# A change to a kernel

A Trainium2 kernel in Tile for eight cores. Each change is traced through the code before it is run; then its result is given, and at the end why.

## The inputs

From the reference program:

~~~python
kernel_name = 'mk_vit_tower_d1_tok_img1024_r4_b50127'
~~~

The reference program's inputs, by name, type and shape, before any split over the cores:

~~~text
x: bfloat16 [64, 3, 96, 96]
L0_tok_W: bfloat16 [256, 768]
L0_tok_b: bfloat16 [256]
L0_tok_class_token: bfloat16 [1, 1, 256]
L0_tok_pos_embedding: bfloat16 [1, 37, 256]
L0_attn_Wq: bfloat16 [256, 256]
L0_attn_bq: bfloat16 [256]
L0_attn_Wk: bfloat16 [256, 256]
L0_attn_bk: bfloat16 [256]
L0_attn_Wv: bfloat16 [256, 256]
L0_attn_bv: bfloat16 [256]
L0_attn_Wo: bfloat16 [256, 256]
L0_attn_bo: bfloat16 [256]
L0_attn_R: bfloat16 [16, 16]
L0_ffn_rms_w: bfloat16 [256]
L0_ffn_gate_w: bfloat16 [8, 256]
L0_ffn_W1: bfloat16 [8, 256, 1024]
L0_ffn_b1: bfloat16 [8, 1024]
L0_ffn_W2: bfloat16 [8, 1024, 256]
L0_ffn_b2: bfloat16 [8, 256]
~~~

## The kernel

This version passes the check below.

~~~python
import numpy as np
import ml_dtypes
import concourse.bass as bass
from concourse import mybir
from concourse.libnrt import ArmIdentity, get_dma_mask_from_physical
F32 = mybir.dt.float32
FR = mybir.dt.float32r
BF = mybir.dt.bfloat16
F16 = mybir.dt.float16
I32 = mybir.dt.int32
ALU = mybir.AluOpType
ACT = mybir.ActivationFunctionType
AX = mybir.AxisListType
ENG = mybir.EngineType
PSUM = bass.MemoryType.PSUM
NB = 8
S = 38
T = NB * S
GR = [(0, 3), (3, 3), (6, 2)]
E = 8
CAP = 296
def input_shard_spec():
    return {"x": (("core_a", "core_b", "hbm"), None, None, None)}
def _consts():
    bf = ml_dtypes.bfloat16
    i = np.arange(128)
    c1 = np.eye(128, dtype=np.float32).astype(bf)
    c = np.zeros((128, 4 * 128), np.float32)
    c[:, 0:128] = (i[:, None] // 16) == (i[None, :] // 16)
    c[:, 128:256] = i[:, None] < i[None, :]
    for t in range(114):
        n = t % S
        if n < 37:
            c[n, 256 + t] = 1
            c[37, 256 + t] = n > 0
            c[38, 256 + t] = n == 0
    c[0:16, 384:512] = np.arange(16)[:, None] == (i[None, :] % 16)
    f = np.zeros((128, 168), np.float32)
    for t in range(114):
        f[t, t // S] = (t % S) < 37
        f[t, 3] = (t % S) < 37
    f[:, 4] = 1e-5
    f[:, 5] = 1e-11
    f[:, 6] = 1e-8
    f[:, 7] = i
    f[:, 8] = i + 128
    f[:, 9] = i + 256
    for g, (_, nb) in enumerate(GR):
        f[:, 10 + g] = np.where((i < nb * S) & (i % S < 37), -1e20, 1e20)
    f[:, 16:144] = np.eye(128)
    f[:, 144:168] = np.arange(24) % 8 != 0
    iota = np.broadcast_to(np.arange(CAP, dtype=np.float16), (128, CAP)).copy()
    return c1, c.astype(bf), f, iota
def kernel(tc, ins, outs):
    nc = tc.nc
    out = outs[0]
    c1_d, c2_d, cf_d, io_d = _consts()
    c1_d = nc.inline_tensor(c1_d, name="c1_c")
    c2_d = nc.inline_tensor(c2_d, name="c2_c")
    cf_d = nc.inline_tensor(cf_d, name="cf_c")
    io_d = nc.inline_tensor(io_d, name="io_c")
    V, A, P, G = nc.vector, nc.scalar, nc.tensor, nc.gpsimd
    SP = nc.sync
    from contextlib import ExitStack
    st = ExitStack()
    with st:
        sb = st.enter_context(tc.tile_pool(name="sb", bufs=1))
        wk = st.enter_context(tc.tile_pool(name="wk", bufs=3))
        x = ins["x"]
        xsb = [sb.tile([72, 16 * 96], BF, name=f"x{g}", tag="x3", bufs=6) for g in range(2)]
        wt_sb = sb.tile([128, 2, 768], BF, name="wt_sb", tag="x3", bufs=6)
        wa = {n: sb.tile([128, 2, 256], BF, name=f"w{n}_sb") for n in "qkvo"}
        idt = sb.tile([128, 128], BF, name="idt")
        c2 = sb.tile([128, 512], BF, name="c2")
        cf = sb.tile([128, 168], F32, name="cf")
        iota = sb.tile([128, CAP], F16, name="iota")
        p39 = sb.tile([128, 256], BF, name="p39")
        b6 = sb.tile([6, 128], BF, name="b6")
        rms8 = sb.tile([8, 256], BF, name="rms8")
        r16 = sb.tile([16, 16], BF, name="r16")
        rows = sb.tile([128, 2, 256], BF, name="rows")
        gw = sb.tile([8, 256], BF, name="gw")
        b2 = sb.tile([128, 256], BF, name="b2")
        ohT = sb.tile([128, T], BF, name="ohT")
        b1 = sb.tile([128, 1024], BF, name="b1")
        w1 = [sb.tile([128, 2, 1024], BF, name=f"w1_{e}") for e in range(E)]
        w2 = [sb.tile([128, 8, 256], BF, name=f"w2_{e}") for e in range(E)]
        wz = sb.tile([128, 256], BF, name="wz")
        for t in (wz, p39, rows, b2):
            V.memset(t[:], 0.0)
        def ldx(g):
            SP.dma_start(out=xsb[g][:], in_=x[4 * g:4 * g + 4].rearrange("b c (gh ph) w -> (b c gh) (ph w)", ph=16))
        def ldw(eng, n):
            eng.dma_start(out=wa[n][:], in_=ins[f"L0_attn_W{n}"][:, :].rearrange("(t p) k -> p t k", p=128))
        A.dma_start(out=idt[:], in_=c1_d[:, :])
        ldx(0)
        ldx(1)
        A.dma_start(out=wt_sb[:], in_=ins["L0_tok_W"][:, :].rearrange("(t p) k -> p t k", p=128))
        A.preload_act_table_set("natural_log_exp_and_others")
        SP.dma_start(out=c2[:], in_=c2_d[:, :])
        ldw(SP, "k")
        SP.dma_start(out=p39[0:37, :], in_=ins["L0_tok_pos_embedding"][0])
        ldw(SP, "q")
        SP.dma_start(out=cf[:], in_=cf_d[:, :])
        ldw(SP, "v")
        ldw(SP, "o")
        G.dma_start(out=p39[37:38, :], in_=ins["L0_tok_b"][:].unsqueeze(0))
        G.dma_start(out=p39[38:39, :], in_=ins["L0_tok_class_token"][0])
        G.dma_start(out=b6[0:2, :], in_=ins["L0_attn_bq"][:].rearrange("(t p) -> t p", p=128))
        G.dma_start(out=b6[2:4, :], in_=ins["L0_attn_bk"][:].rearrange("(t p) -> t p", p=128))
        G.dma_start(out=r16[:], in_=ins["L0_attn_R"][:, :])
        G.dma_start(out=b6[4:6, :], in_=ins["L0_ffn_rms_w"][:].rearrange("(t p) -> t p", p=128))
        pt = sb.tile([128, 2, 3, T], BF, name="pt")
        ptz = pt[:].rearrange("p h c (b s) -> p (h c b) s", s=S)
        V.memset(ptz[:, :, 0:1], 0.0)
        V.memset(ptz[:, :, 37:38], 0.0)
        ones = sb.tile([128, 128], BF, name="ones")
        V.memset(ones[:], 1.0)
        onesf = sb.tile([128, 8], F32, name="onesf")
        V.memset(onesf[:], 1.0)
        G.dma_start(out=rows[0:1, 0, :], in_=ins["L0_attn_bv"][:].unsqueeze(0))
        G.dma_start(out=rows[0:1, 1, :], in_=ins["L0_attn_bo"][:].unsqueeze(0))
        G.dma_start(out=gw[:], in_=ins["L0_ffn_gate_w"][:, :])
        G.dma_start(out=rms8[:], in_=ins["L0_ffn_rms_w"][:].unsqueeze(0).to_broadcast([8, 256]))
        G.dma_start(out=iota[:], in_=io_d[:, :])
        G.dma_start(out=b2[0:8, :], in_=ins["L0_ffn_b2"][:, :])
        G.memset(b1[:], 0.0)
        G.dma_start(out=b1[0:8, :], in_=ins["L0_ffn_b1"][:, :])
        for e in range(E):
            SP.dma_start(out=w1[e][:], in_=ins["L0_ffn_W1"][e].rearrange("(t p) f -> p t f", p=128))
            SP.dma_start(out=w2[e][:], in_=ins["L0_ffn_W2"][e].rearrange("(t p) d -> p t d", p=128))
        idb = idt[:]
        blk = c2[:, 0:128]
        tri = c2[:, 128:256]
        e39 = c2[:, 256:384]
        rep = c2[0:16, 384:512]
        idf = cf[:, 16:144]
        bdn = sb.tile([128, 128], FR, name="bdn")
        bd1 = sb.tile([128, 128], FR, name="bd1")
        idr = sb.tile([128, 128], FR, name="idr")
        xh = sb.tile([128, 3, 256], BF, name="xh")
        G.tensor_scalar(bdn[:], blk, -1.0 / 32.0, None, op0=ALU.mult)
        G.tensor_copy(bd1[:], blk)
        G.memset(xh[96:128, 0:2, :], 0.0)
        G.memset(xh[64:128, 2, :], 0.0)
        G.tensor_copy(idr[:], idf)
        h2 = sb.tile([128, 3, 256], F32, name="h2")
        G.memset(h2[96:128, 0:2, :], 0.0)
        G.memset(h2[64:128, 2, :], 0.0)
        psF = st.enter_context(tc.tile_pool(name="psF", bufs=1, space=PSUM))
        psA_cm = tc.tile_pool(name="psA", bufs=4, space=PSUM)
        psA = psA_cm.__enter__()
        def bank(shape, dt=F32):
            return psA.tile(shape, dt, tag="b", name="bank")
        hp0 = psF.tile([128, 256], F32, tag="f0", name="hp0")
        hp1 = psF.tile([128, 256], F32, tag="f1", name="hp1")
        hp2 = psF.tile([128, 256], F32, tag="f3", name="hp2")
        fill = psF.tile([128, 512], F32, tag="f2", name="fill")
        hps = [hp0[:], hp1[:], hp2[:]]
        def warm(n, n_=256):
            for _ in range(n):
                P.matmul(fill[:, 0:n_], wz[:, 0:128], wz[:, 0:n_], start=True, stop=True)
        warm(13)
        def pad(n, n_=256):
            for _ in range(n):
                tc.keep_in_program_order(P.matmul(fill[:, 256:256 + n_], wz[:, 0:128], wz[:, 0:n_], start=True, stop=True))
        wtT = sb.tile([128, 6, 256], BF, name="wtT", tag="x3", bufs=6)
        def xpose(g):
            xp = sb.tile([72, 6, 16, 16], BF, name=f"xp{g}", tag="x3", bufs=6)
            xv = xsb[g][:].rearrange("p (ph gw pw) -> p gw ph pw", ph=16, gw=6)
            tc.keep_in_program_order(V.tensor_copy(xp[:, 0:3], xv[:, 0:3]))
            tc.keep_in_program_order(V.tensor_copy(xp[:, 3:6], xv[:, 3:6]))
            return xp
        def xturn(g, xp):
            for hh in range(2):
                tp = bank([128, 6, 72], BF)
                for gwi in range(6):
                    P.transpose(tp[:, gwi, :], xp[:, gwi, hh * 8:(hh + 1) * 8, :].rearrange("p a b -> p (a b)"), idb[0:72, 0:72])
                src = tp[:].rearrange("p gw (b c gh) -> p c b gh gw", b=4, c=3)
                dst = pt[:, hh].rearrange("p c (b s) -> p c b s", s=S)[:, :, 4 * g:4 * g + 4, 1:37].rearrange(
                    "p c b (gh gw) -> p c b gh gw", gh=6)
                for c in range(3):
                    if c == 1:
                        tc.keep_in_program_order(V.tensor_copy(dst[:, c], src[:, c]))
                    else:
                        A.copy(dst[:, c], src[:, c])
        def wpose(h):
            tp = bank([128, 3, 256], BF)
            for k in range(3):
                for t in range(2):
                    P.transpose(tp[:, k, t * 128:(t + 1) * 128], wt_sb[:, t, (h * 3 + k) * 128:(h * 3 + k + 1) * 128], idb)
            if h == 0:
                V.tensor_copy(wtT[:, h * 3:h * 3 + 3, :], tp[:])
            else:
                A.copy(wtT[:, h * 3:h * 3 + 3, :], tp[:])
        for g, (b0, nb) in enumerate(GR):
            P.matmul(hps[g][0:nb * S, :], e39[:, 0:nb * S], p39[:], start=True, stop=False)
        xps = [xpose(0), xpose(1)]
        xturn(0, xps[0])
        pad(2)
        xturn(1, xps[1])
        wpose(0)
        wpose(1)
        wT = {}
        def apose(n, eng):
            wT[n] = sb.tile([128, 2, 256], FR, name=f"wT{n}")
            tp = bank([128, 2, 256], BF)
            for k in range(2):
                for t in range(2):
                    P.transpose(tp[:, k, t * 128:(t + 1) * 128], wa[n][:, t, k * 128:(k + 1) * 128], idb)
            if eng is A:
                A.copy(wT[n][:], tp[:])
            else:
                V.tensor_copy(wT[n][:], tp[:])
        apose("k", A)
        apose("q", V)
        apose("v", A)
        apose("o", A)
        mp = bank([128, 6], BF)
        P.transpose(mp[:], b6[:], idb[0:6, 0:6])
        bqk = sb.tile([128, 6], F32, name="bqk")
        A.copy(bqk[:], mp[:])
        rp = bank([128, 128])
        P.matmul(rp[:].rearrange("p (h d) -> p h d", h=8), rep, r16[:].unsqueeze(1).to_broadcast([16, 8, 16]), start=True, stop=True)
        rps = sb.tile([128, 128], F32, name="rps")
        A.activation(rps[:], rp[:], ACT.Copy, scale=0.25)
        bdr = sb.tile([128, 128], FR, name="bdr")
        G.tensor_tensor(bdr[:], rps[:], blk, op=ALU.mult)
        xlT = sb.tile([128, 2, T], FR, name="xlT")
        for g, (b0, nb) in enumerate(GR):
            m, t0 = nb * S, b0 * S
            hp = hps[g]
            for hh in range(2):
                for c in range(3):
                    P.matmul(hp[0:m, :], pt[:, hh, c, t0:t0 + m], wtT[:, c * 2 + hh, :], start=False, stop=(hh == 1 and c == 2))
        pad(8)
        xls, mvs, rss = [], [], []
        def pin(i):
            tc.keep_in_program_order(i)
        def ln_stats(g):
            m = GR[g][1] * S
            s6 = wk.tile([128, 6], F32, name="l16")
            mv = wk.tile([128, 2], F32, name="l1mv")
            rs = wk.tile([128, 1], F32, name="rs")
            pin(V.bn_stats(s6[0:m, :], hps[g][0:m, :]))
            pin(V.bn_aggr(mv[0:m, :], s6[0:m, :]))
            pin(A.activation(rs[0:m], mv[0:m, 1:2], ACT.Ln, bias=cf[0:m, 4:5]))
            pin(A.activation(rs[0:m], rs[0:m], ACT.Exp, scale=-0.5))
            mvs.append(mv)
            rss.append(rs)
        def ln_norm(g):
            m = GR[g][1] * S
            xl = wk.tile([128, 256], F32, name="xl")
            pin(V.tensor_scalar(xl[0:m, :], hps[g][0:m, :], mvs[g][0:m, 0:1], rss[g][0:m, 0:1], op0=ALU.subtract, op1=ALU.mult))
            xls.append(xl)
        ln_stats(0)
        ln_stats(1)
        ln_norm(0)
        ln_stats(2)
        ln_norm(1)
        ln_norm(2)
        gc = sb.tile([8, 256], F32, name="gc")
        gm = sb.tile([8, 1], F32, name="gm")
        pin(G.tensor_tensor(gc[:], gw[:], rms8[:], op=ALU.mult))
        pin(V.tensor_reduce(gm[:], gc[:], axis=AX.X, op=ALU.add))
        pin(G.tensor_scalar(gm[:], gm[:], 1.0 / 256, None, op0=ALU.mult))
        pin(G.tensor_scalar(gc[:], gc[:], gm[:, 0:1], None, op0=ALU.subtract))
        for g, (b0, nb) in enumerate(GR):
            m, t0 = nb * S, b0 * S
            tp = bank([128, 2, 128])
            if g:
                pad(4)
            for k in range(2):
                P.transpose(tp[:, k, 0:m], xls[g][0:m, k * 128:(k + 1) * 128], idf[0:m, 0:m])
            if g == 1:
                V.tensor_copy(xlT[:, :, t0:t0 + m], tp[:, :, 0:m])
            else:
                A.copy(xlT[:, :, t0:t0 + m], tp[:, :, 0:m])
        qk = {}
        def proj(n, bi):
            raw = sb.tile([128, 2, T], FR, name=f"{n}T", tag="q", bufs=4)
            sq = sb.tile([128, 2, T], FR, name=f"{n}sq", tag="q", bufs=4)
            for o in range(2):
                pq = bank([128, T])
                for k in range(2):
                    P.matmul(pq[:], wT[n][:, k, o * 128:(o + 1) * 128], xlT[:, k, :], start=(k == 0), stop=(k == 1))
                A.activation(sq[:, o, :], pq[:], ACT.Square, bias=bqk[:, bi + o:bi + o + 1])
                (pin if n == "k" else id)(V.tensor_scalar(raw[:, o, :], pq[:], bqk[:, bi + o:bi + o + 1], None, op0=ALU.add))
            qk[n] = (raw, sq)
        kp = sb.tile([128, 3, 256], FR, name="kp")
        vs = sb.tile([128, 3, 256], F32, name="vs")
        vx = sb.tile([128, 3, 4, 256], FR, name="vx", tag="v12")
        qp = sb.tile([128, 2, T], FR, name="qp")
        zb = sb.tile([128, 2, T], F32, name="zb")
        pad(2)
        proj("k", 2)
        pad(1)
        for g, (b0, nb) in enumerate(GR):
            m, t0 = nb * S, b0 * S
            vv = bank([128, 256])
            P.matmul(vv[0:m, :], ones[:, 0:m], rows[:, 0, :], start=True, stop=False)
            for k in range(2):
                P.matmul(vv[0:m, :], xlT[:, k, t0:t0 + m], wT["v"][:, k, :], start=False, stop=(k == 1))
            A.copy(vs[0:m, g, :], vv[0:m, :])
            for b in range(nb):
                (G if (g, b) in ((0, 2), (1, 2)) else V).tensor_scalar(vx[0:m, g, b, :], vs[0:m, g, :], cf[0:m, b:b + 1], None, op0=ALU.mult)
        for g, (b0, nb) in enumerate(GR):
            m, t0 = nb * S, b0 * S
            kk = bank([128, 256])
            for o in range(2):
                P.matmul(kk[0:m, o * 128:(o + 1) * 128], qk["k"][0][:, o, t0:t0 + m], bdr[:], start=True, stop=False)
                P.matmul(kk[0:m, o * 128:(o + 1) * 128], qk["k"][1][:, o, t0:t0 + m], bdn[:], start=False, stop=True)
            A.activation(kp[0:m, g, :], kk[0:m, :], ACT.Exp)
        proj("q", 0)
        pad(2)
        for o in range(2):
            pq = bank([128, T])
            P.matmul(pq[:], bdr[:], qk["q"][0][:, o, :], start=True, stop=False)
            P.matmul(pq[:], bdn[:], qk["q"][1][:, o, :], start=False, stop=True)
            A.activation(qp[:, o, :], pq[:], ACT.Exp)
        oT = sb.tile([128, 2, T], FR, name="oT")
        kvb = sb.tile([128, 2, NB, 128], FR, name="kvb", tag="t8", bufs=2)
        pks = {}
        for g, (b0, nb) in enumerate(GR):
            m = nb * S
            for o in range(2):
                pk = bank([128, nb, 128])
                P.matmul(pk[:], kp[0:m, g, o * 128:(o + 1) * 128], vx[0:m, g, 0:nb, o * 128:(o + 1) * 128], start=True, stop=True)
                V.tensor_tensor(kvb[:, o, b0:b0 + nb, :], pk[:], blk.unsqueeze(1).to_broadcast([128, nb, 128]), op=ALU.mult)
            if g == 0:
                for o in range(2):
                    pd = bank([128, T])
                    P.matmul(pd[:], bd1[:], qp[:, o, :], start=True, stop=True)
                    A.activation(zb[:, o, :], pd[:], ACT.Ln, bias=cf[:, 6:7])
                    A.activation(zb[:, o, :], zb[:, o, :], ACT.Exp, scale=-1.0)
            if g == 1:
                gp = bank([128, 2, 8])
                for k in range(2):
                    P.transpose(gp[:, k, :], gc[:, k * 128:(k + 1) * 128], idf[0:8, 0:8])
                bp = bank([128, 8, 8], BF)
                for j in range(8):
                    P.transpose(bp[:, j, :], b1[0:8, j * 128:(j + 1) * 128], idb[0:8, 0:8])
                b1T = sb.tile([128, 8, 8], F32, name="b1T")
                A.copy(b1T[:], bp[:])
                gT = sb.tile([128, 2, 8], F32, name="gT")
                A.copy(gT[:], gp[:])
        for g, (b0, nb) in enumerate(GR):
            tc.keep_in_program_order(P.matmul(hps[g][0:nb * S, :], ones[:, 0:nb * S], rows[:, 1, :], start=False, stop=False, skip_group_check=True))
        pad(4)
        for g, (b0, nb) in enumerate(GR):
            m, t0 = nb * S, b0 * S
            if g:
                pad(3)
            po = bank([128, 2, 128])
            for o in range(2):
                for b in range(nb):
                    P.matmul(po[:, o, b * S:(b + 1) * S], kvb[:, o, b0 + b, :], qp[:, o, (b0 + b) * S:(b0 + b + 1) * S], start=True, stop=True)
            V.tensor_tensor(oT[:, :, t0:t0 + m], po[:, :, 0:m], zb[:, :, t0:t0 + m], op=ALU.mult)
        for g, (b0, nb) in enumerate(GR):
            m, t0 = nb * S, b0 * S
            for o in range(2):
                P.matmul(hps[g][0:m, :], oT[:, o, t0:t0 + m], wT["o"][:, o, :], start=False, stop=(o == 1), skip_group_check=True)
        lg = bank([128, 3, 9])
        mx = sb.tile([128, 3], F32, name="mx")
        eq = sb.tile([128, 3, 8], F32, name="eq")
        ohb = sb.tile([128, 3, 128], BF, name="ohb")
        G.memset(ohb[:], 0.0)
        oh9 = sb.tile([128, 3, 9], BF, name="oh9")
        ohi, ohx = oh9[:, :, 1:9], oh9[:, :, 0:8]
        G.memset(oh9[:], 0.0)
        sc = sb.tile([128, 3], F32, name="sc")
        G.memset(sc[:], 0.0)
        P.matmul(lg[:, :, 8], idf, cf[:, 10:13], start=True, stop=True)
        for g, (b0, nb) in enumerate(GR):
            m = nb * S
            A.copy(h2[0:m, g, :], hps[g][0:m, :])
            tp = bank([128, 2, 128])
            for k in range(2):
                P.transpose(tp[:, k, :], h2[:, g, k * 128:(k + 1) * 128], idf)
            xT = wk.tile([128, 2, 128], F32, name="xT")
            if g == 0:
                V.tensor_copy(xT[:], tp[:])
            else:
                A.copy(xT[:], tp[:])
            for k in range(2):
                P.matmul(lg[:, g, 0:8], xT[:, k, :], gT[:, k, :], start=(k == 0), stop=(k == 1))
        for g, (b0, nb) in enumerate(GR):
            m = nb * S
            s6 = wk.tile([128, 6], F32, name="l26")
            mv = wk.tile([128, 2], F32, name="l2mv")
            V.bn_stats(s6[0:m, :], hps[g][0:m, :])
            V.bn_aggr(mv[0:m, :], s6[0:m, :])
            A.activation(sc[0:m, g:g + 1], mv[0:m, 1:2], ACT.Ln, bias=cf[0:m, 5:6], scale=1.0 + 1e-6)
            A.activation(sc[0:m, g:g + 1], sc[0:m, g:g + 1], ACT.Exp, scale=-0.5)
            if g == 0:
                mv0 = mv
            else:
                nms = wk.tile([128, 1], F32, name="nms")
                G.tensor_scalar(nms[0:m], mv[0:m, 0:1], sc[0:m, g:g + 1], -1.0, op0=ALU.mult, op1=ALU.mult)
                A.activation(xh[0:m, g, :], hps[g][0:m, :], ACT.Identity, scale=sc[0:m, g:g + 1], bias=nms[0:m, 0:1])
        tc.keep_in_program_order(G.tensor_scalar(xh[0:114, 0, :], h2[0:114, 0, :], mv0[0:114, 0:1], sc[0:114, 0:1], op0=ALU.subtract, op1=ALU.mult))
        every = sb.tile([128, 3, 8, 256], BF, name="every", tag="v12")
        tc.keep_in_program_order(G.memset(every[:], 0.0))
        pad(12)
        tc.keep_in_program_order(V.tensor_reduce(mx[:], lg[:], axis=AX.X, op=ALU.max))
        V.tensor_tensor(eq[:], lg[:, :, 0:8], mx[:].unsqueeze(2).to_broadcast([128, 3, 8]), op=ALU.is_ge)
        for g in range(3):
            V.tensor_tensor_scan(oh9[:, g, 1:9], onesf[:], eq[:, g, :], 0.0, op0=ALU.mult, op1=ALU.max)
        V.tensor_tensor(ohb[:, :, 0:8], ohi, ohx, op=ALU.subtract)
        cnt = bank([128, 8])
        for g in range(3):
            P.matmul(cnt[:], ones[:], ohb[:, g, 0:8], start=(g == 0), stop=(g == 2))
        cum = bank([128, 4, 8])
        for g in range(3):
            for g2 in range(3):
                P.matmul(cum[:, g, :], ones[:], ohi[:, g2, :] if g2 < g else ohx[:, g2, :], start=(g2 == 0), stop=False)
            P.matmul(cum[:, g, :], tri, ohb[:, g, 0:8], start=False, stop=True)
        for g2 in range(3):
            P.matmul(cum[:, 3, :], ones[:], ohx[:, g2, :], start=(g2 == 0), stop=(g2 == 2))
        pad(6)
        regs = sb.tile([128, 16], I32, name="regs")
        V.tensor_scalar(regs[:, 0:8], cnt[:], 1.0, None, op0=ALU.max)
        _, cnts = nc.values_load_multi_w_load_instructions(regs[0:1, 0:8], engines=[ENG.PE, ENG.Activation, ENG.DVE], min_val=1, max_val=CAP,
                                                           skip_runtime_bounds_check_because="counts of at most CAP tokens, clamped to 1 from below")
        shP = [P.shape_register(e) for e in range(E)]
        shB = [P.shape_register(E + e) for e in range(E)]
        shA = [A.shape_register(e) for e in range(E)]
        for e in range(0, E, 2):
            P.move_shape([shP[e], shB[e], shP[e + 1], shB[e + 1]], [[(1, cnts[e])], [(0, cnts[e])], [(1, cnts[e + 1])], [(0, cnts[e + 1])]])
        for e in range(0, E, 4):
            A.move_shape(shA[e:e + 4], [[(1, cnts[i]), (512, 2)] for i in range(e, e + 4)])
        lt = sb.tile([128, 3, 8], F32, name="lt")
        slot = sb.tile([128, 3], F32, name="slot")
        V.tensor_tensor(lt[:], cum[:, 0:3, :], ohb[:, :, 0:8], op=ALU.mult)
        V.tensor_reduce(slot[:], lt[:], axis=AX.X, op=ALU.add)
        sl = sb.tile([128, 3, CAP], BF, name="sl")
        for g in range(3):
            V.tensor_scalar(sl[:, g, :], iota[:], slot[:, g:g + 1], cf[:, 3:4], op0=ALU.is_equal, op1=ALU.mult)
        slr = sb.tile([128, 3], FR, name="slr")
        tc.keep_in_program_order(V.tensor_copy(slr[:], slot[:]))
        V.tensor_copy(regs[:, 8:16], cum[:, 3, :])
        _, stv = nc.values_load_multi_w_load_instructions(regs[0:1, 8:16], engines=[ENG.DVE, ENG.Activation], min_val=0, max_val=CAP,
                                                          skip_runtime_bounds_check_because="prefix sums of counts that add up to CAP")
        ld = sb.tile([128, 3, 9], F32, name="ld")
        ex = sb.tile([128, 3, 9], F32, name="ex")
        V.tensor_tensor(ld[:], lg[:], mx[:].unsqueeze(2).to_broadcast([128, 3, 9]), op=ALU.subtract)
        for g in range(3):
            A.activation(ex[:, g, :], ld[:, g, :], ACT.Exp, scale=sc[:, g:g + 1])
        tc.keep_in_program_order(A.preload_act_table_set("silu_and_others"))
        den = sb.tile([128, 3], F32, name="den")
        score = sb.tile([128, 3], F32, name="score")
        V.tensor_reduce(den[:], ex[:], axis=AX.X, op=ALU.add)
        V.reciprocal(score[:], den[:])
        pid = nc.partition_id()
        N = S - 1
        h2p = sb.tile([128, 3, 256], F32, name="h2p")
        scp = sb.tile([128, 3], F32, name="scp")
        for bl in range(3):
            n = 3 if bl < 2 else 2
            nc.sync.dma_start(out=h2p[bl * N:(bl + 1) * N, 0:n, :], in_=h2[bl * S:bl * S + N, 0:n, :])
            nc.sync.dma_start(out=scp[bl * N:(bl + 1) * N, 0:n], in_=score[bl * S:bl * S + N, 0:n])
        def packed(ap):
            return ap.rearrange("p (b s) -> p b s", s=S)[:, :, 0:N]
        xst = sb.tile([128, 2, 2 * CAP], BF, name="xst")
        G.memset(xst[:, :, CAP:], 0.0)
        pxs = [psF.tile([128, 512], F32, tag="f3" if k else "f0", name=f"px{k}") for k in range(2)]
        for g in range(3):
            for k in range(2):
                P.matmul(pxs[k][:, 0:CAP], xh[:, g, k * 128:(k + 1) * 128], sl[:, g, :], start=(g == 0), stop=(g == 2), skip_group_check=True)
        for k in range(2):
            if k == 0:
                A.activation(xst[:, k, 0:CAP], pxs[k][:, 0:CAP], ACT.Copy, scale=bqk[:, 4:5])
            else:
                V.tensor_scalar(xst[:, k, 0:CAP], pxs[k][:, 0:CAP], bqk[:, 5:6], None, op0=ALU.mult)
        slT = sb.tile([128, 3, NB * N], BF, name="slT")
        slb = sb.tile([128, NB * N], F16, name="slb")
        tps = psF.tile([128, T], F32, tag="f2", name="tps")
        tpo = psF.tile([128, T], BF, tag="f1", name="tpo")
        psA_cm.__exit__(None, None, None)
        psB_cm = tc.tile_pool(name="psB", bufs=1, space=PSUM, reuse_waits="tile")
        psB = psB_cm.__enter__()
        hpt = [psB.tile([128, 2, 512], F32, name=f"hp{i}") for i in range(2)]
        yp = [pxs[1], pxs[0]]
        ys = sb.tile([128, 2, CAP * 2], BF, name="ys")
        V.memset(ys[:, :, CAP:384], 0.0)
        xs = [xst] + [sb.tile([128, 2, CAP], BF, name=f"xs{e}", tag="x3" if e < 7 else "q", bufs=6 if e < 7 else 4) for e in range(1, E)]
        hs = [sb.tile([128, 8, 512], BF, name=f"hs{i}", tag="t8", bufs=2) for i in range(2)]
        def mm(*args, **kw):
            tc.keep_in_program_order(P.matmul(*args, **kw))
        def up(e, jj):
            hp = hpt[jj % 2]
            for j2 in range(2):
                j = jj * 2 + j2
                o = hp[:, j2, 0:CAP].shape_from_register(shP[e])
                mm(o, b1[:, j * 128:(j + 1) * 128], idt[:, e:e + 1].to_broadcast([128, CAP]).shape_from_register(shB[e]), start=True, stop=False)
                for k in range(2):
                    mm(o, w1[e][:, k, j * 128:(j + 1) * 128], xs[e][:, k, 0:CAP].shape_from_register(shP[e]), start=False, stop=(k == 1))
            A.activation(hs[e % 2][:, jj * 2:jj * 2 + 2, :].shape_from_register(shA[e]), hp[:].shape_from_register(shA[e]), ACT.Silu)
        def down(e, d):
            for j in range(8):
                mm(yp[d][:, 0:CAP].shape_from_register(shP[e]), w2[e][:, j, d * 128:(d + 1) * 128],
                   hs[e % 2][:, j, 0:CAP].shape_from_register(shP[e]), start=(j == 0), stop=(j == 7))
            yo = ys[:, d, bass.ds(stv[e], CAP) if e else slice(0, CAP)]
            if d == 0 or e < 7:
                tc.keep_in_program_order(V.tensor_copy(yo, yp[d][:, 0:CAP]))
            else:
                A.copy(yo, yp[d][:, 0:CAP])
        def pick(e):
            if e < E:
                tc.keep_in_program_order(V.tensor_copy(xs[e][:], xst[:, :, bass.ds(stv[e], CAP)]))
        pick(1)
        up(0, 0)
        up(0, 1)
        for g, (b0, nb) in enumerate(GR):
            m, t0 = nb * S, b0 * S
            tc.keep_in_program_order(P.transpose(tpo[:, t0:t0 + m], ohb[0:m, g, :], idb[0:m, 0:m]))
            tc.keep_in_program_order(P.matmul(tps[:, t0:t0 + m], slr[0:m, g:g + 1].to_broadcast([m, 128]), idr[0:m, 0:m], start=True, stop=True))
        up(0, 2)
        up(0, 3)
        tc.keep_in_program_order(V.tensor_copy(slb[:].rearrange("p (b s) -> p b s", s=N), packed(tps[:])))
        tc.keep_in_program_order(V.tensor_copy(ohT[:, 0:NB * N].rearrange("p (b s) -> p b s", s=N), packed(tpo[:])))
        pick(2)
        pys = [psF.tile([128, 256], F32, tag="f2", name="py0"), psF.tile([128, 256], F32, tag="f1", name="py1")]
        def bias2(g):
            b0, nb = GR[g]
            mm(pys[g][0:nb * N, :], ohT[:, b0 * N:(b0 + nb) * N], b2[:], start=True, stop=False, skip_group_check=True)
        for e in range(E):
            pick(e + 3)
            if 2 <= e < 5:
                tc.keep_in_program_order(V.tensor_scalar(slT[:, e - 2, :], slb[:], cf[:, 5 + e:6 + e], None, op0=ALU.is_equal))
            if e + 1 < E:
                up(e + 1, 0)
                up(e + 1, 1)
                down(e, 0)
                up(e + 1, 2)
                up(e + 1, 3)
                down(e, 1)
                if e == 1:
                    bias2(0)
                    bias2(1)
            else:
                down(e, 0)
                down(e, 1)
        psB_cm.__exit__(None, None, None)
        psC = st.enter_context(tc.tile_pool(name="psC", bufs=1, space=PSUM, reuse_waits="tile"))
        KT = [(0, 128), (128, 128), (256, 128)]
        yt = sb.tile([128, 3, 256], BF, name="yt")
        res = sb.tile([128, 3, 256], BF, name="res")
        G.memset(res[:], 0.0)
        tpd = [psC.tile([128, 3, 128], BF, name=f"tpd{d}") for d in range(3)]
        pys.append(psC.tile([128, 256], F32, name="py2"))
        for d in range(2):
            for i, (k0, kn) in enumerate(KT):
                tc.keep_in_program_order(P.transpose(tpd[d if i else 2 * d][:, i, :], ys[:, d, k0:k0 + kn], idb))
            if d == 1:
                bias2(2)
            if d == 0:
                pin(V.tensor_copy(yt[:, :, 0:128], tpd[d][:]))
            else:
                pin(A.copy(yt[:, 0, 128:256], tpd[2][:, 0, :]))
                pin(V.tensor_copy(yt[:, 1:3, 128:256], tpd[d][:, 1:3, :]))
        for g, d in ((0, 0), (0, 1), (1, 0), (1, 1), (2, 0), (2, 1)):
            b0, nb = GR[g]
            m = nb * N
            for i in range(3):
                mm(pys[g][0:m, d * 128:(d + 1) * 128], slT[:, i, b0 * N:(b0 + nb) * N], yt[:, i, d * 128:(d + 1) * 128],
                   start=False, stop=(i == 2), skip_group_check=True)
            if d:
                pin(V.scalar_tensor_tensor(res[0:m, g, :], pys[g][0:m, :], scp[0:m, g:g + 1], h2p[0:m, g, :], op0=ALU.mult, op1=ALU.add))
        HALF = [(1, 4), (4, 8)]
        with tc.collective(replica_groups=[list(range(8))], shared_outs=[every[:]], sems=6) as cc:
            by_logical = {ArmIdentity(k, n=128).logical: ArmIdentity(k, n=128).pa for k in range(128)}
            for arm in tc.SwitchCoreId([ENG.Pool], n=128):
                r = arm.logical % 8
                base = arm.logical - r
                pas = [by_logical[base + i] for i in range(8)]
                if r:
                    for g in range(3):
                        cc.remote_dma(every[:, g, r, :], res[:, g, :], remote_sem=cc.sems[g + 3 * (r >= 4)], pid=pas[0].pnc, routing_id=pas[0].rid,
                                      dma_engine_mask=get_dma_mask_from_physical(arm.pa.phys, pas[0].phys))
                else:
                    cc.wait_entry_barrier(synchronizes=[every[:]])
                    for g in range(3):
                        for h, (r0, r1) in enumerate(HALF):
                            total = sum(bin(get_dma_mask_from_physical(p.phys, pas[0].phys)).count("1") for p in pas[r0:r1])
                            cc.wait_inc(cc.sems[g + 3 * h], total, acquire=[every[:, g, r0:r1, :]])
        ov = out[:, :, :].rearrange("(r b) n d -> r (b n) d", r=8)
        with tc.If(pid == 0):
            for g, (b0, nb) in enumerate(GR):
                (nc.scalar if g == 1 else nc.sync).dma_start(out=ov[0, b0 * N:(b0 + nb) * N, :], in_=res[0:nb * N, g, :])
            for g, (b0, nb) in enumerate(GR):
                for h, (r0, r1) in enumerate(HALF):
                    (nc.scalar if h else nc.sync).dma_start(out=ov[r0:r1, b0 * N:(b0 + nb) * N, :].rearrange("r p d -> p r d"), in_=every[0:nb * N, g, r0:r1, :])
~~~

## The check

Each version is built for the chip and then run in the instruction-level simulator with its race detector on. The run must end, and the outputs must be finite and agree with the reference within bounds. A version can fail by a data race, a semaphore race, a deadlock, NaN or inf, wrong values, a read of memory that it has not written, or a refusal by the build. The simulator fills memory that was never written with NaN and refuses most reads of bytes that still belong to an earlier tile. Tile gives a tile its slot at its first write; tiles of one tag take their slots in the order in which the code first writes them, while other ready work may be reordered; a deadlock over slots is found when the kernel is built.

## Change 1, to the kernel above

~~~diff
--- before.py
+++ after.py
@@ -497,14 +497,15 @@
                     mm(o, w1[e][:, k, j * 128:(j + 1) * 128], xs[e][:, k, 0:CAP].shape_from_register(shP[e]), start=False, stop=(k == 1))
             A.activation(hs[e % 2][:, jj * 2:jj * 2 + 2, :].shape_from_register(shA[e]), hp[:].shape_from_register(shA[e]), ACT.Silu)
         def down(e, d):
+            acc = hpt[0][:, 0, :] if (e, d) == (7, 1) else yp[d]
             for j in range(8):
-                mm(yp[d][:, 0:CAP].shape_from_register(shP[e]), w2[e][:, j, d * 128:(d + 1) * 128],
+                mm(acc[:, 0:CAP].shape_from_register(shP[e]), w2[e][:, j, d * 128:(d + 1) * 128],
                    hs[e % 2][:, j, 0:CAP].shape_from_register(shP[e]), start=(j == 0), stop=(j == 7))
             yo = ys[:, d, bass.ds(stv[e], CAP) if e else slice(0, CAP)]
-            if d == 0 or e < 7:
-                tc.keep_in_program_order(V.tensor_copy(yo, yp[d][:, 0:CAP]))
-            else:
-                A.copy(yo, yp[d][:, 0:CAP])
+            if d == 1 or e < 7:
+                tc.keep_in_program_order(V.tensor_copy(yo, acc[:, 0:CAP]))
+            else:
+                pin(A.copy(yo, acc[:, 0:CAP]))
         def pick(e):
             if e < E:
                 tc.keep_in_program_order(V.tensor_copy(xs[e][:], xst[:, :, bass.ds(stv[e], CAP)]))
~~~

### Trace

1. The diff, hunk by hunk.
   - `acc = hpt[0][:, 0, :] if (e, d) == (7, 1) else yp[d]`: for one call only, the accumulator moves from `yp[1]` (which is `pxs[0]`) to the first bank of `hpt[0]` in pool psB.
   - The matmul destination becomes `acc[:, 0:CAP]` under `shP[e]`.
   - `d == 0 or e < 7` becomes `d == 1 or e < 7`: for e = 7 the d = 0 copy goes to A, pinned, and the d = 1 copy goes to V, pinned. Both copies read `acc[:, 0:CAP]`, a fixed 296 columns.

2. Engines and operands. `yo` for e = 7 uses `stv[7]`, and `stv` is loaded for `[ENG.DVE, ENG.Activation]`, so either engine can form the address. The source is fp32 PSUM, the destination bf16 SBUF. The PSUM page of the Trainium skill lets both VectorE and ScalarE read PSUM. `pin` is defined well before. These operands are legal.

3. Does the new accumulator clobber a live `hpt[0]`? `up(7, 2)` is the last user: jj = 2, so `hpt[0]`. Its Silu reads `hp[:]` under `shA[7]` and writes `hs[1]` chunks 4 and 5. `down(7, 0)` and `down(7, 1)` come later in program order. `down(7, 1)` with j = 0, `start=True`, overwrites the bank after that Silu by the tracked write-after-read dependency, and the j = 4 matmul needs that Silu's result anyway. No race here.

4. Is the group well formed? Eight matmuls, start at j = 0, stop at j = 7, all on one 2 KiB bank: `hpt[0]` is `[128, 2, 512]` fp32, so `[:, 0, :]` is exactly 512 × 4 = 2048 bytes. `start` clears bits in that bank only, and no other group is open there. Sound.

5. Which columns of `acc` are written? `shP[e]` holds `[(1, cnts[e])]`, so a matmul writes `cnts[e]` columns, not 296. Writers of `hpt[0][:, 0, :]`:
   - `up(0, 0)`, first trip: columns 0 to cnts[0]−1.
   - `up(0, 2)`: the same range.
   - `up(3, 0)`, middle trip: columns 0 to cnts[3]−1.
   - `up(7, 2)`, last: 0 to cnts[7]−1.
   - `down(7, 1)`: 0 to cnts[7]−1.

   The union is 0 to max(cnts)−1. The 296 counted tokens (8 × 37) are shared by eight experts, averaging 37 each; the maximum reaches 296 only if one expert takes every token.

6. How did the passing form avoid this? `yp[0]` and `yp[1]` are `pxs`, whose `[:, 0:CAP]` was written in full by `P.matmul(pxs[k][:, 0:CAP], ..., sl[:, g, :])`, with no shape register. Later partial writes therefore leave finite old values in the tail, and the 296-column copy reads defined bytes of its own tile. `hpt` has no such full write: no memset and no unshaped matmul touch it.

7. Does the passing code ever read the tail of `hpt`? The only reader is the Silu with `hp[:].shape_from_register(shA[e])`, `[(1, cnts), (512, 2)]`, which stops at the count. So `acc[:, 0:CAP]` on V is the first read past max(cnts).

8. What lies in those bytes? psF holds four banks (f0, f1, f2, f3) and psA four. psA is closed, and psB's two tiles of two banks take the four it freed. Those banks were written by `bank(...)` tiles such as `pq`, `[128, T]`, 304 columns. Columns past max(cnts) thus hold another tile's data, or in places none at all. The check refuses a read of such bytes.

9. Could the tail be harmless? It lands at ys columns stv[7]+cnts[7] = 296 onward, where slot matches are zero. Even so the source read itself is refused, before any zero weight applies; the destination does not help.

10. Remaining place: psC reuses psB's banks, and its transposes come after `down(7, 1)` in pinned P order. Their slot waits end with the V copy, which waits on nothing from psC. No cycle. The A copy for d = 0 reads fully written `pxs[1]`.

11. Weighing: ordering, engines and groups close. The 296-column read of a bank written only up to the largest count does not, on every schedule, unless one expert owns all tokens. The forecast is a refused read of bytes that `hpt[0]` never wrote.

Verdict before the run: it reads memory that it has not written, or goes out of bounds (chance of passing: 4 in 100).

### Result

The version read memory that it had not written, or went out of bounds.

~~~text
concourse.bass_interp.WorkerFailure: Worker process crashed during simulation: 1 (exit code 1), 2 (exit code 1), 3 (exit code 1), 4 (exit code 1), 5 (exit code 1), 6 (exit code 1), 7 (exit code 1), 8 (exit code 1)
Worker 1 raised RuntimeError: Attempt to read data for psum tensor hp0_806 (id: 55) accessed memory that's potentially conflicting with
- bank_506 (line 154, id: 35)
- bank_535 (line 154, id: 41)
~~~

## Trying a fix

Steps 5 and 8 hold: `hp0_806` is `hpt[0]`, read to 296 columns by the (7, 1) copy, and `bank_506` and `bank_535` are psA tiles left under the unwritten tail. A repair must write all 296 columns before that copy, as `pxs` had been.

~~~diff
--- before.py
+++ after.py
@@ -499,4 +499,6 @@
         def down(e, d):
             acc = hpt[0][:, 0, :] if (e, d) == (7, 1) else yp[d]
+            if (e, d) == (7, 1):
+                mm(acc[:, 0:CAP], wz[:, 0:128], xst[:, 0, CAP:2 * CAP], start=True, stop=True)
             for j in range(8):
                 mm(acc[:, 0:CAP].shape_from_register(shP[e]), w2[e][:, j, d * 128:(d + 1) * 128],
~~~

The added group writes zeros to all 296 columns, so the copy finds bytes of its own tile. The eight matmuls then restart the bank and overwrite the counted columns; the tail stays zero. It follows the last Silu on `hpt[0]` by a tracked dependency and allocates nothing: `wz` and the upper half of `xst` are live and zero. The remaining risk is a fault in the swapped copies or the psC hand-over that the stopped run had hidden; both look ordered. Chance of passing: 90 in 100.

The patched version passed the check.

The run confirms that a full-width write under the new tile lets the 296-column copy pass, and it shows no second fault in the swapped copies or the psC hand-over. The patched version was not run on a chip. The patch cures the fault, keeps the whole change and adds one matmul. "A repair must write all 296 columns" is too strong: a copy bounded by the count would also avoid the tail.

## Why change 1 failed

The rule is the check's stated refusal to read bytes that still belong to an earlier tile. A new tile owns only the bytes that have been written under it. Before the change, the same fixed-width copy read `pxs`, whose `pxs[k][:, 0:CAP]` had been written without a shape register, and the only reader of `hpt` was the Silu, which stops at the count.

On a chip the stray columns land in `ys` from column 296 or later, where `slT` is zero, as slots stay below 296. Finite stale data would then vanish, while an infinite or NaN pattern would not. Which bits lie there is not printed, so harm is unclear (not run).

The trace in hindsight. Step 5 decided it, with step 6 giving the contrast. Step 9 is loose in one number: "It lands at ys columns stv[7]+cnts[7] = 296 onward". The refused tail begins at `stv[7]` plus the largest count, which is 296 only if expert 7 is the fullest and is not empty; otherwise it is later. The zero weights hold either way. Step 8 gave `pq` as an example of the earlier tiles; the message shows only the name that every `bank(...)` tile carries. It also shows for worker 1 that the read met bytes of earlier tiles. The patched version bears out steps 3, 4 and 10 as far as the check can: the moved accumulator, its group and the psC reuse passed unchanged.

To carry over. When an accumulator is moved to another PSUM tile and its writes are shaped by a register, check that the writes under the new tile's name together cover every column that the fixed-width copy reads, or bound the copy by what has been written.
